# A change to a kernel

A Trainium2 kernel in Tile for eight cores. Each change is traced through the code before it is run; then its result is given, and at the end why.

## The inputs

From the reference program:

~~~python
kernel_name = 'mk_adj_resnorm_d2_adj_256_572df4'
def setup_float32(seed: int = 0):
    np.random.seed(seed)
    _w = jnp.asarray
    def _rec_inputs():
        import jax
        import jax.numpy as jnp
        _gk = jax.random.key(0)
        x = -0.0002928 + 1 * jax.random.normal(jax.random.fold_in(_gk, 1), (16, 1024, 256), jnp.float32)
        _a = jax.random.bernoulli(jax.random.fold_in(_gk, 2), 0.015625, (1024, 1024))
        _a = jnp.logical_or(_a, jnp.swapaxes(_a, -1, -2))
        _a = jnp.logical_or(_a, jnp.eye(1024, dtype=bool))
        _af = _a.astype(jnp.float32)
        _af = _af * jax.random.uniform(jax.random.fold_in(_gk, 3), (1024, 1024), jnp.float32, 0.05, 5.06092)
        adj = _af
        return x, adj
    x, adj = _rec_inputs()
    def _L0_gnn_setup():
        import jax, jax.numpy as jnp
        import numpy as np
        HEADS = 4
        key = jax.random.key(0)
        k1, k2, k3 = jax.random.split(key, 3)
        B, N, C = (16, 1024, 256)
        x = jax.random.normal(k1, (B, N, C), dtype=jnp.float32)
        para = jnp.ones((1, C, 32, 32), dtype=jnp.float32)
        adj = jax.random.normal(k2, (N, N), dtype=jnp.float32)
        kv_w = jax.random.normal(k3, (C, 2 * C), dtype=jnp.float32) * 0.02
        return {'x': x, 'para': para, 'adj': adj, 'kv_w': kv_w}
    _L0_gnn_all = _L0_gnn_setup()
    _L0_gnn_in = {k: v for k, v in _L0_gnn_all.items() if k in ('para', 'kv_w', )}
    del _L0_gnn_all
    def _L1_gnn_setup():
        import jax, jax.numpy as jnp
        import numpy as np
        N = 6890
        B = 32
        IN_DIM = 256
        HID_DIM = 128
        def _make_adj(key):
            a = jax.random.uniform(key, (N, N), dtype=jnp.float32)
            a = (a < 0.001).astype(jnp.float32)
            a = jnp.maximum(a, a.T)
            deg = jnp.sum(a, axis=1, keepdims=True)
            return a / jnp.maximum(deg, 1.0)
        def _graph_conv(x, adj, w_loop, w_neigh, b):
            loop = jnp.einsum('bnd,dh->bnh', x, w_loop)
            neigh = jnp.einsum('nm,bmh->bnh', adj, jnp.einsum('bnd,dh->bnh', x, w_neigh))
            return loop + neigh + b
        key = jax.random.key(0)
        k = jax.random.split(key, 8)
        s1 = 1.0 / np.sqrt(IN_DIM)
        s2 = 1.0 / np.sqrt(HID_DIM)
        return {'x': jax.random.normal(k[0], (B, N, IN_DIM), dtype=jnp.float32), 'adj': _make_adj(k[1]), 'w1_loop': jax.random.normal(k[2], (IN_DIM, HID_DIM), dtype=jnp.float32) * s1, 'w1_neigh': jax.random.normal(k[3], (IN_DIM, HID_DIM), dtype=jnp.float32) * s1, 'b1': jnp.zeros((HID_DIM,), dtype=jnp.float32), 'w2_loop': jax.random.normal(k[4], (HID_DIM, IN_DIM), dtype=jnp.float32) * s2, 'w2_neigh': jax.random.normal(k[5], (HID_DIM, IN_DIM), dtype=jnp.float32) * s2, 'b2': jnp.zeros((IN_DIM,), dtype=jnp.float32)}
    _L1_gnn_all = _L1_gnn_setup()
    _L1_gnn_in = {k: v for k, v in _L1_gnn_all.items() if k in ('w1_loop', 'w1_neigh', 'b1', 'w2_loop', 'w2_neigh', 'b2', )}
    del _L1_gnn_all
    return {
        "x": x,
        "adj": adj,
        "L0_gnn_para": _L0_gnn_in["para"],
        "L0_gnn_kv_w": _L0_gnn_in["kv_w"],
        "L1_gnn_w1_loop": _L1_gnn_in["w1_loop"],
        "L1_gnn_w1_neigh": _L1_gnn_in["w1_neigh"],
        "L1_gnn_b1": _L1_gnn_in["b1"],
        "L1_gnn_w2_loop": _L1_gnn_in["w2_loop"],
        "L1_gnn_w2_neigh": _L1_gnn_in["w2_neigh"],
        "L1_gnn_b2": _L1_gnn_in["b2"],
    }
def setup_inputs():
    return {k: jnp.asarray(v).astype(jnp.bfloat16) for k, v in setup_float32(0).items()}
~~~

## The kernel

This version passes the check below. Parts that the changes do not touch are left out, as marked.

~~~python
import concourse.bass as bass
import concourse.tile as tile
from concourse import mybir
from concourse.libnrt import (
    PhysicalAddress,
    get_dma_mask_from_physical,
    logical_to_physical_core_id,
)
from concourse.masks import make_identity
_N_CORES = 8
F32 = mybir.dt.float32
BF16 = mybir.dt.bfloat16
# ... lines 13 to 15 left out
NB = 2
N = 1024
C = 256
REC_LO = 1e-30
REC_HI = 1e26
def input_shard_spec():
    return {"x": (("core_a", "core_b", "hbm"), None, None)}
# ... lines 23 to 48 stand in the diff
    out = outs[0]
    kscale = (1.0 + 1e-06) / (8.0 + 1e-06)
    from contextlib import ExitStack
# ... lines 52 to 58 stand in the diff
        x_nat = [keep.tile([128, 8, C], BF16, name=f"xn{b}") for b in range(NB)]
        adj_n = keep.tile([128, 8, N], BF16, name="adj_n")
        adjT = keep.tile([128, 8, N], BF16, name="adjT")
        para = const.tile([128, 2, N], BF16, name="para")
        kvw = const.tile([128, 2, 2 * C], BF16, name="kvw")
        w1n = const.tile([128, 2, 128], BF16, name="w1n")
        w1l = const.tile([128, 2, 128], BF16, name="w1l")
        w2n = const.tile([128, C], BF16, name="w2n")
        w2l = const.tile([128, C], BF16, name="w2l")
        b1b = const.tile([128, 1], BF16, name="b1b")
        b1 = const.tile([128, 1], F32, name="b1")
        b2p = const.tile([128, C], BF16, name="b2p")
        ones = const.tile([128, 128], BF16, name="ones")
        ident = const.tile([128, 128], BF16, name="ident")
# ... lines 73 to 82 stand in the diff
        nc.sync.dma_start_transpose(out=xT[1][:], in_=x[1])
        nc.sync.dma_start(out=x_nat[1][:], in_=x[1].rearrange("(t p) c -> p t c", p=128))
        nc.vector.memset(ones[:], 1.0)
        nc.gpsimd.memset(mhalf[:], -0.5)
        make_identity(nc, ident[:])
        nc.sync.dma_start(out=w1n[:], in_=ins["L1_gnn_w1_neigh"][:, :].rearrange("(k p) m -> p k m", p=128))
        nc.sync.dma_start(out=w1l[:], in_=ins["L1_gnn_w1_loop"][:, :].rearrange("(k p) m -> p k m", p=128))
        nc.sync.dma_start(out=w2n[:], in_=ins["L1_gnn_w2_neigh"][:, :])
        nc.sync.dma_start(out=w2l[:], in_=ins["L1_gnn_w2_loop"][:, :])
        nc.sync.dma_start(out=b1b[:], in_=ins["L1_gnn_b1"][:].unsqueeze(1))
        nc.gpsimd.memset(b2p[:], 0.0)
        nc.sync.dma_start(out=b2p[0:1, :], in_=ins["L1_gnn_b2"][:].unsqueeze(0))
        nc.gpsimd.tensor_copy(out=b1[:], in_=b1b[:])
        nc.sync.dma_start_transpose(out=adjT[:], in_=adj[:, :])
        c_bc = [keep.tile([128, 512 if b == 0 else N], F32, name=f"cbc{b}") for b in range(NB)]
        nbias = [keep.tile([128, 8], F32, name=f"nb{b}") for b in range(NB)]
# ... lines 99 to 105 stand in the diff
        wgp = ctx.enter_context(tc.sbuf_pool(name="wgp", bufs=9))
        pp = ctx.enter_context(tc.sbuf_pool(name="pp", bufs=17))
# ... lines 108 to 114 stand in the diff
            if eng == "a":
                nc.scalar.activation(out=out, in_=in_, func=ACT.Copy)
# ... lines 117 to 162 stand in the diff
            if h is None:
                nc.scalar.activation(out=th[:].rearrange("p a m -> p (a m)"), in_=c_bc[b][:], func=ACT.Tanh,
                                     bias=nbias[b][:, u:u + 1], scale=1.0 / 512.0)
                aj = adj_n[:, u, :].rearrange("p (a m) -> p a m", a=2)
            else:
                src = cps[b][:, 0:512] if h == 0 else c_bc[b][:]
                for j in range(2):
                    nc.scalar.activation(out=th[:, j, :], in_=src, func=ACT.Tanh,
                                         bias=nbias[b][:, 2 * u + j:2 * u + j + 1], scale=1.0 / 512.0)
                aj = adj_n[:, 2 * u:2 * u + 2, h * 512:(h + 1) * 512]
            thi = th[:].bitcast(mybir.dt.uint16)
            nc.vector.tensor_scalar(out=thi, in0=thi, scalar1=0x7FFF, scalar2=None, op0=ALU.bitwise_and)
            if sub_eng == "p":
                nc.gpsimd.tensor_scalar(out=th[:], in0=th[:], scalar1=1.0, scalar2=-1.0, op0=ALU.mult, op1=ALU.add)
            else:
                nc.vector.tensor_scalar(out=th[:], in0=th[:], scalar1=1.0, scalar2=None, op0=ALU.subtract)
            g = wgp.tile([128, 2, 512], BF16, name="wgt")
            nc.vector.tensor_tensor(out=g[:], in0=th[:], in1=aj, op=ALU.mult)
            for j in range(2):
                if h is None:
                    wg[b, j, u] = g[:, j, :]
                else:
                    wg[b, h, 2 * u + j] = g[:, j, :]
# ... lines 186 to 220 stand in the diff
                nc.tensor.matmul(s[:, i, :], lhsT=kT[b][i * 64:(i + 1) * 64, pr, mt * 128:(mt + 1) * 128],
                                 rhs=qT[b][i * 64:(i + 1) * 64, pr, h * 512:(h + 1) * 512], start=True, stop=True)
# ... lines 223 to 250 stand in the diff
            mv = l1.tile([128, n, 2], F32, name="mv" + tag, bufs=4)
            rs = l1.tile([128, n], F32, name="rs" + tag, bufs=4)
            for j in range(n):
                nc.vector.bn_stats(out=st[:, j, :], in_=src[:, j0 + j, :])
            for j in range(n):
                nc.vector.bn_aggr(out=mv[:, j, :], in_=st[:, j, :])
            ve = l1.tile([128, n], F32, name="ve" + tag, bufs=4)
            nc.vector.tensor_scalar(out=ve[:], in0=mv[:, :, 1], scalar1=float(eps), scalar2=None, op0=ALU.add)
            nc.gpsimd.tensor_tensor(out=rs[:], in0=ve[:], in1=mhalf[:, 0:n], op=ALU.pow)
            return mv, rs
        y3 = {}
        t1 = {}
        yT = {}
        hT = {}
        uT = {}
        def l1_tiles(b):
            if b not in yT:
                yT[b] = l1.tile([128, 2, N], BF16, name="yT", bufs=2)
                t1[b] = l1.tile([128, 8, 128], BF16, name="t1", bufs=2)
                hT[b] = l1.tile([128, N], BF16, name="h1T", bufs=2)
                uT[b] = l1.tile([128, N], BF16, name="uT", bufs=2)
                for h in range(2):
# ... lines 273 to 279 stand in the diff
                add_eng.tensor_tensor(out=p[:, j0:j1, :], in0=p[:, j0:j1, :], in1=x_nat[b][:, h * 4 + j0:h * 4 + j1, :],
                                      op=ALU.add)
                mv, rs = ln_stats(p, j0, j1, 1e-5, "a%d" % step_)
                y = l1.tile([128, step_, C], BF16, name="y%d" % step_, bufs=2 if tail else 1)
# ... lines 284 to 289 stand in the diff
                        nc.tensor.transpose(w[:, ct, j * 128:(j + 1) * 128], y[:, j, ct * 128:(ct + 1) * 128], ident[:])
# ... lines 291 to 297 stand in the diff
                    for k in range(2):
# ... lines 299 to 386 stand in the diff
            cnt = l1.tile([128, 1], F32, name="cnt", bufs=2)
            cb = l1.tile([128, 1], BF16, name="cb", bufs=2)
            ci = l1.tile([128, 1], mybir.dt.int32, name="ci", bufs=2)
            rv = recs[b][:].rearrange("p a c -> p (a c)")
            nc.vector.tensor_scalar(out=ok[:], in0=rv, scalar1=REC_LO, scalar2=None, op0=ALU.is_ge)
            nc.vector.scalar_tensor_tensor(out=ok2[:], in0=rv, scalar=REC_HI, in1=ok[:], op0=ALU.is_le, op1=ALU.mult)
            nc.vector.tensor_reduce(out=cnt[:], in_=ok2[:], op=ALU.add, axis=mybir.AxisListType.X)
# ... lines 394 to 398 left out
        def fallback(b, ci):
            ET = mybir.EngineType
            val = nc.values_load(ci[0:1, 0:1], engines=[ET.PE, ET.Activation, ET.DVE, ET.Pool], min_val=0, max_val=4096)
            with tc.If(val < 4096):
                for h in range(2):
                    fp = l1.tile([128, 4, C], BF16, name="fp", bufs=1)
                    for j in range(4):
# ... lines 406 to 412 stand in the diff
                                                 rhs=kT[b][i * 64:(i + 1) * 64, pr, hh * 512:(hh + 1) * 512],
                                                 start=True, stop=True)
# ... lines 415 to 422 stand in the diff
                                                 accum_out=den[:])
                            nc.vector.reciprocal(out=den[:], in_=den[:])
                            wt = wtile([128, 8, 128], BF16)
                            for mt in range(8):
                                nc.tensor.transpose(wt[:, mt, :], fe[:, mt * 128:(mt + 1) * 128], ident[:])
                            ft = scb[:, N:2 * N].rearrange("p (t c) -> p t c", t=8)
                            nc.vector.tensor_copy(out=ft, in_=wt[:])
                            wo = wtile([128, 64])
                            for mt in range(8):
                                nc.tensor.matmul(wo[:], lhsT=ft[:, mt, :], rhs=vA[b][:, mt, hd, 0:64],
                                                 start=(mt == 0), stop=(mt == 7))
# ... lines 434 to 456 stand in the diff
            state["n"] += 1
            lo, hi = t0 * 128, (t0 + nt) * 128
            sv = stage[:, b, lo * C:hi * C]
            ov = out[:, :, :].rearrange("(r b) n c -> b r n c", b=2)[b]
            nc.sync.dma_start(out=ov[0, lo:hi].rearrange("(t p) c -> p t c", p=128), in_=o[:])
            for arm in tc.SwitchCoreId([mybir.EngineType.Pool], n=256):
                par = arm.node_id_4 & 1
                rank = arm.logical % 8
                base = arm.logical % 128 - rank
                root = logical_to_physical_core_id(base, par, trn_type="TRN2")
                if rank == 0:
                    if not state["entered"]:
                        cc.wait_entry_barrier(synchronizes=[stage[:]])
                    total = 0
                    for r in range(1, 8):
                        ps = logical_to_physical_core_id(base + r, par, trn_type="TRN2")
                        total += get_dma_mask_from_physical(ps, root).bit_count()
                    cc.wait_inc(sem, total, acquire=[sv])
                else:
                    pa = PhysicalAddress.from_phys(root, node_id=arm.node_id_4)
                    cc.remote_dma(sv[rank].rearrange("(t p c) -> p t c", p=128, c=C), o[:], remote_sem=sem,
                                  pid=pa.pnc, routing_id=pa.rid,
                                  dma_engine_mask=get_dma_mask_from_physical(arm.pa.phys, root))
            state["entered"] = True
            with tc.If(pid == 0):
                nc.sync.dma_start(out=ov[1:8, lo:hi].rearrange("r (p f) c -> p r (f c)", p=128),
                                  in_=sv[1:8].rearrange("r (p f) -> p r f", p=128))
# ... lines 484 to 540 stand in the diff
~~~

## The check

Each version is built for the chip and then run in the instruction-level simulator with its race detector on. The run must end, and the outputs must be finite and agree with the reference within bounds. A version can fail by a data race, a semaphore race, a deadlock, NaN or inf, wrong values, a read of memory that it has not written, or a refusal by the build. The simulator fills memory that was never written with NaN and refuses most reads of bytes that still belong to an earlier tile. Tile gives a tile its slot at its first write; tiles of one tag take their slots in the order in which the code first writes them, while other ready work may be reordered; a deadlock over slots is found when the kernel is built.

## Change 1, to the kernel above

~~~diff
--- before.py
+++ after.py
@@ -23,26 +23,43 @@
 class Background:
     def __init__(self):
         self.gens = []
-    def push(self, gen, front=False):
-        if front:
-            self.gens.insert(0, gen)
-        else:
-            self.gens.append(gen)
-    def run(self, budget):
-        spent = 0
-        while self.gens and spent < budget:
-            try:
-                spent += next(self.gens[0])
-            except StopIteration:
-                self.gens.pop(0)
+        self.ready = {}
+        self.t = 0.0
+        self.hold = None
+    def push(self, gen):
+        self.gens.append(gen)
+        self.ready[id(gen)] = self.t
+    def _advance(self, gen):
+        try:
+            kind, ns = next(gen)
+        except StopIteration:
+            self.gens.remove(gen)
+            self.hold = None
+            return
+        if kind != "gap":
+            self.t += ns
+        self.hold = gen if kind == "hold" else None
+        self.ready[id(gen)] = self.t + (ns if kind == "gap" else 0)
+    def fill(self, until):
+        while self.t < until:
+            gen = self.hold or next((g for g in self.gens if self.ready[id(g)] <= self.t), None)
+            if gen is None:
+                return
+            self._advance(gen)
     def finish(self, gen):
         while gen in self.gens:
-            try:
-                next(self.gens[0])
-            except StopIteration:
-                self.gens.pop(0)
+            ready = [g for g in self.gens if self.ready[id(g)] <= self.t]
+            if self.hold:
+                self._advance(self.hold)
+            elif gen in ready:
+                self._advance(gen)
+            elif ready:
+                self._advance(ready[0])
+            else:
+                self.t = min(self.ready[id(g)] for g in self.gens)
     def flush(self):
-        self.run(1e18)
+        while self.gens:
+            self.finish(self.gens[0])
 def kernel(tc: tile.TileContext, ins: dict, outs: list) -> None:
     nc = tc.nc
     x, adj = ins["x"], ins["adj"]
@@ -52,7 +69,9 @@
     with ExitStack() as ctx:
         const = ctx.enter_context(tc.sbuf_pool(name="const", bufs=1))
         keep = ctx.enter_context(tc.sbuf_pool(name="keep", bufs=1))
-        psum = ctx.enter_context(tc.psum_pool(name="psum", bufs=2))
+        psum = ctx.enter_context(tc.psum_pool(name="psum", bufs=3))
+        ctx.enter_context(tc.manual_schedule(engines={mybir.EngineType.PE}))
+        bg = Background()
         pid = nc.sync.partition_id()
         nc.scalar.preload_act_table(ACT.Exp)
         xT = [keep.tile([128, 2, N], BF16, name=f"xT{b}") for b in range(NB)]
@@ -73,10 +92,10 @@
         mhalf = const.tile([128, 8], F32, name="mhalf")
         adj_v = adj[:, :].rearrange("(t p) m -> p t m", p=128)
         nc.sync.dma_start_transpose(out=xT[0][:], in_=x[0])
+        nc.sync.dma_start(out=kvw[:], in_=ins["L0_gnn_kv_w"][:, :].rearrange("(k p) m -> p k m", p=128))
         for t in range(0, 8, 4):
             nc.sync.dma_start(out=adj_n[:, t:t + 4, 0:512], in_=adj_v[:, t:t + 4, 0:512])
         nc.sync.dma_start(out=x_nat[0][:], in_=x[0].rearrange("(t p) c -> p t c", p=128))
-        nc.sync.dma_start(out=kvw[:], in_=ins["L0_gnn_kv_w"][:, :].rearrange("(k p) m -> p k m", p=128))
         pv_ = ins["L0_gnn_para"][:, :, :, :].rearrange("a (k p) h w -> p (a k) (h w)", p=128)
         nc.sync.dma_start(out=para[:], in_=pv_)
         nc.sync.dma_start(out=adj_n[:, :, 512:1024], in_=adj_v[:, :, 512:1024])
@@ -99,7 +118,7 @@
         kT = [keep.tile([128, 2, N], BF16, name=f"kT{b}") for b in range(NB)]
         qT = [keep.tile([128, 2, N], BF16, name=f"qT{b}") for b in range(NB)]
         vA = [keep.tile([128, 8, 4, 65], BF16, name=f"vA{b}") for b in range(NB)]
-        recs = [keep.tile([128, 4, 8], F32, name=f"recs{b}") for b in range(NB)]
+        recs = [keep.tile([128, 8, 4], F32, name=f"recs{b}") for b in range(NB)]
         for b in range(NB):
             nc.gpsimd.memset(vA[b][:, :, :, 64:65], 1.0)
         ph = ctx.enter_context(tc.sbuf_pool(name="ph", bufs=2))
@@ -108,7 +127,7 @@
         l1 = ctx.enter_context(tc.sbuf_pool(name="l1", bufs=1))
         stage = nc.dram_tensor("stage", [8, NB, N * C], BF16)
         def wtile(shape, dt=F32):
-            return psum.tile(shape, dt, tag="w", name="w")
+            return psum.tile(shape, dt, tag="w", name="w", bufs=2)
         def stile(shape):
             return psum.tile(shape, F32, tag="s", name="s")
         def evac(eng, out, in_):
@@ -117,46 +136,48 @@
             else:
                 nc.vector.tensor_copy(out=out, in_=in_)
         cps = {}
-        def cstats(b):
+        def nb_part(b):
             w2 = wtile([128, 8])
             for t in range(8):
                 for k in range(2):
                     nc.tensor.matmul(w2[:, t:t + 1], lhsT=xT[b][:, k, t * 128:(t + 1) * 128], rhs=ones[:, 0:1],
                                      start=(k == 0), stop=(k == 1))
             nc.vector.tensor_scalar(out=nbias[b][:], in0=w2[:], scalar1=-1.0 / 512.0, scalar2=None, op0=ALU.mult)
-            yield 500
-            w = wtile([128, N])
+        def c_part(b, h, w):
+            for k in range(2):
+                nc.tensor.matmul(w, lhsT=ones[:], rhs=xT[b][:, k, h * 512:(h + 1) * 512], start=(k == 0), stop=(k == 1))
+        def cstats(b):
+            nb_part(b)
+            yield "pe", 500
             for h in range(2):
-                for k in range(2):
-                    nc.tensor.matmul(w[:, h * 512:(h + 1) * 512], lhsT=ones[:], rhs=xT[b][:, k, h * 512:(h + 1) * 512],
-                                     start=(k == 0), stop=(k == 1))
-            if b == 0:
-                cps[0] = w
-                nc.vector.tensor_copy(out=c_bc[b][:], in_=w[:, 512:1024])
-            else:
-                nc.vector.tensor_copy(out=c_bc[b][:], in_=w[:])
-            yield 1050
-        def kproj(b, eng, tile_of):
+                w = wtile([128, 512])
+                c_part(b, h, w[:])
+                nc.vector.tensor_copy(out=c_bc[b][:, h * 512:(h + 1) * 512], in_=w[:])
+                yield "pe", 525
+        def k_part(b, kc, h, w):
+            for k in range(2):
+                nc.tensor.matmul(w, lhsT=kvw[:, k, kc * 128:(kc + 1) * 128], rhs=xT[b][:, k, h * 512:(h + 1) * 512],
+                                 start=(k == 0), stop=(k == 1))
+        def v_part(b, t, w):
+            for k in range(2):
+                nc.tensor.matmul(w, lhsT=xT[b][:, k, t * 128:(t + 1) * 128], rhs=kvw[:, k, C:2 * C],
+                                 start=(k == 0), stop=(k == 1))
+        def v_evac(b, t0, t1_, w, eng):
+            evac(eng, vA[b][:, t0:t1_, :, 0:64], w.rearrange("p t (h d) -> p t h d", h=4))
+        def kproj(b):
             for kc in range(2):
-                w = tile_of([128, N])
-                for k in range(2):
-                    for h in range(2):
-                        nc.tensor.matmul(w[:, h * 512:(h + 1) * 512], lhsT=kvw[:, k, kc * 128:(kc + 1) * 128],
-                                         rhs=xT[b][:, k, h * 512:(h + 1) * 512], start=(k == 0), stop=(k == 1))
-                evac(eng, kT[b][:, kc, :], w[:])
-                yield 1050
-        def vproj(b, eng):
-            for g in range(2):
-                w = wtile([128, 4, C])
-                for j in range(4):
-                    t = g * 4 + j
-                    for k in range(2):
-                        nc.tensor.matmul(w[:, j, :], lhsT=xT[b][:, k, t * 128:(t + 1) * 128],
-                                         rhs=kvw[:, k, C:2 * C], start=(k == 0), stop=(k == 1))
-                    if j == 1:
-                        yield 525
-                evac(eng, vA[b][:, g * 4:(g + 1) * 4, :, 0:64], w[:].rearrange("p t (h d) -> p t h d", h=4))
-                yield 525
+                for h in range(2):
+                    w = wtile([128, 512])
+                    k_part(b, kc, h, w[:])
+                    evac("v", kT[b][:, kc, h * 512:(h + 1) * 512], w[:])
+                    yield "pe", 525
+        def vproj(b):
+            for g in range(4):
+                w = wtile([128, 2, C])
+                for j in range(2):
+                    v_part(b, g * 2 + j, w[:, j, :])
+                v_evac(b, g * 2, g * 2 + 2, w[:], "v")
+                yield "pe", 525
         wg = {}
         def wg_unit(b, h, u, sub_eng):
             th = ph.tile([128, 2, 512], F16, name="th", bufs=3)
@@ -186,35 +207,38 @@
         def wg_units(b, h, sub_eng):
             for u in range(8 if h is None else 4):
                 wg_unit(b, h, u, sub_eng)
-                yield 500
+                act(1100)
+                yield "gap", 1500
+        def g_evac(b, h, ct, w):
+            tmp = ph.tile([128, 512], BF16, name="gtmp", bufs=2)
+            nc.vector.tensor_tensor(out=tmp[:], in0=w, in1=para[:, ct, h * 512:(h + 1) * 512], op=ALU.mult)
+            nc.vector.tensor_scalar(out=qT[b][:, ct, h * 512:(h + 1) * 512], in0=tmp[:], scalar1=-1.0, scalar2=0.0,
+                                    op0=ALU.mult, op1=ALU.max)
         def gpart(b, h):
-            w = wtile([128, 2, 512])
+            for ct in range(2):
+                w = wtile([128, 512])
+                for t in range(8):
+                    nc.tensor.matmul(w[:], lhsT=x_nat[b][:, t, ct * 128:(ct + 1) * 128], rhs=wg[b, h, t],
+                                     start=(t == 0), stop=(t == 7))
+                    if t % 2:
+                        yield "hold", 525
+                g_evac(b, h, ct, w[:])
             for t in range(8):
-                g = wg.pop((b, h, t))
-                for ct in range(2):
-                    nc.tensor.matmul(w[:, ct, :], lhsT=x_nat[b][:, t, ct * 128:(ct + 1) * 128], rhs=g,
-                                     start=(t == 0), stop=(t == 7))
-                yield 525
-            tmp = ph.tile([128, 2, 512], BF16, name="gtmp", bufs=1)
-            for ct in range(2):
-                nc.vector.tensor_tensor(out=tmp[:, ct, :], in0=w[:, ct, :], in1=para[:, ct, h * 512:(h + 1) * 512], op=ALU.mult)
-                nc.vector.tensor_scalar(out=qT[b][:, ct, h * 512:(h + 1) * 512], in0=tmp[:, ct, :], scalar1=-1.0, scalar2=0.0,
-                                        op0=ALU.mult, op1=ALU.max)
-            yield 0
-        def interleave(a, b_):
-            done = object()
-            while True:
-                u = next(a, done)
-                v = next(b_, done) if (u is not done) else done
-                if u is done:
-                    break
-                yield (u if u is not done else 0) + (v if v is not done else 0)
-            yield from b_
+                wg.pop((b, h, t))
+            flags.add(("g", b, h))
         def chain(*gens):
             for g in gens:
                 yield from g
+        flags = set()
+        def after(f0, f1, gen):
+            while f0 not in flags or f1 not in flags:
+                yield "gap", 300
+            yield from gen
         pre = {}
         Pt = {}
+        sched = {"act": 0.0, "done": []}
+        def act(ns):
+            sched["act"] = max(sched["act"], bg.t) + ns
         def step(b, h, pr, mt):
             s = stile([128, 2, 512])
             for i in range(2):
@@ -223,28 +247,31 @@
             p = pp.tile([128, 2, 512], BF16, name="p")
             nc.scalar.activation(out=p[:], in_=s[:], func=ACT.Exp, scale=float(kscale))
             Pt[b, h, pr, mt] = p
+            bg.t += 263 if mt % 2 == 0 else 480
+            sched["act"] = max(sched["act"], bg.t + 150) + 904
+            sched["done"].append(sched["act"])
         def pre_tile(b, h):
             if (b, h) not in pre:
                 pre[b, h] = l1.tile([128, 4, C], BF16, name="pre", bufs=2)
             return pre[b, h]
-        def pv_norm(b, h, pr, w, j0, j1):
-            wv = w[:, j0:j1, 0:130].rearrange("p t (h d) -> p t h d", d=65)
-            rec = recs[b][:, h * 2 + pr, j0 * 2:j1 * 2].rearrange("p (t h) -> p t h", h=2)
-            nc.vector.reciprocal(out=rec, in_=wv[:, :, :, 64])
-            nc.vector.tensor_tensor(
-                out=pre_tile(b, h)[:, j0:j1, pr * 128:(pr + 1) * 128].rearrange("p t (h d) -> p t h d", d=64),
-                in0=wv[:, :, :, 0:64], in1=rec.unsqueeze(3).to_broadcast([128, j1 - j0, 2, 64]), op=ALU.mult)
+        def pv_norm(b, h, pr, i, w, j0, j1):
+            rec = recs[b][:, (h * 2 + pr) * 2 + i, j0:j1]
+            nc.vector.reciprocal(out=rec, in_=w[:, j0:j1, 64])
+            c0 = pr * 128 + i * 64
+            nc.vector.tensor_tensor(out=pre_tile(b, h)[:, j0:j1, c0:c0 + 64], in0=w[:, j0:j1, 0:64],
+                                    in1=rec.unsqueeze(2).to_broadcast([128, j1 - j0, 64]), op=ALU.mult)
         def pv(b, h, pr):
-            w = wtile([128, 4, 256])
+            yield "gap", 1300
             ps = [Pt.pop((b, h, pr, mt)) for mt in range(8)]
-            for j in range(4):
-                for i in range(2):
+            for i in range(2):
+                w = wtile([128, 4, 65])
+                for j in range(4):
                     for mt in range(8):
-                        nc.tensor.matmul(w[:, j, i * 65:(i + 1) * 65], lhsT=ps[mt][:, i, j * 128:(j + 1) * 128],
+                        nc.tensor.matmul(w[:, j, :], lhsT=ps[mt][:, i, j * 128:(j + 1) * 128],
                                          rhs=vA[b][:, mt, pr * 2 + i, :], start=(mt == 0), stop=(mt == 7))
-                yield 600
-            pv_norm(b, h, pr, w, 0, 4)
-            yield 0
+                    yield "hold", 290
+                pv_norm(b, h, pr, i, w, 0, 4)
+            flags.add(("pv", b, h, pr))
         def ln_stats(src, j0, j1, eps, tag):
             n = j1 - j0
             st = l1.tile([128, n, 6], F32, name="st" + tag, bufs=4)
@@ -273,7 +300,9 @@
                     y3[b, h] = l1.tile([128, 4, C], BF16, name="y3", bufs=4)
         def l1_front(b, h, p, tail=False):
             l1_tiles(b)
+            p = pre_tile(b, h) if p is None else p
             step_ = 2 if tail else 4
+            ys = {}
             for j0 in range(0, 4, step_):
                 j1 = j0 + step_
                 add_eng = nc.vector if tail else nc.gpsimd
@@ -284,6 +313,11 @@
                 for j in range(step_):
                     nc.vector.tensor_scalar(out=y[:, j, :], in0=p[:, j0 + j, :], scalar1=mv[:, j, 0:1], scalar2=rs[:, j:j + 1],
                                             op0=ALU.subtract, op1=ALU.mult)
+                ys[j0] = y
+            yield "gap", 8000
+            for j0 in range(0, 4, step_):
+                j1 = j0 + step_
+                y = ys[j0]
                 w = wtile([128, 2, step_ * 128], BF16)
                 for ct in range(2):
                     for j in range(step_):
@@ -291,7 +325,10 @@
                 n0 = (h * 4 + j0) * 128
                 evac("a" if tail else "v", yT[b][:, :, n0:n0 + step_ * 128], w[:])
                 nc.gpsimd.tensor_scalar(out=y3[b, h][:, j0:j1, :], in0=y[:], scalar1=3.0, scalar2=0.0, op0=ALU.mult, op1=ALU.add)
-                yield 150 * step_
+                yield "pe", 150 * step_
+            yield "gap", 1500
+            for j0 in range(0, 4, step_):
+                j1 = j0 + step_
                 w = wtile([128, step_, 128])
                 for j in range(step_):
                     t = h * 4 + j0 + j
@@ -299,88 +336,87 @@
                         nc.tensor.matmul(w[:, j, :], lhsT=yT[b][:, k, t * 128:(t + 1) * 128], rhs=w1n[:, k, :],
                                          start=(k == 0), stop=(k == 1))
                 evac("v", t1[b][:, h * 4 + j0:h * 4 + j1, :], w[:])
-                yield 150 * step_
-        h1w = {}
-        def l1_mid_a(b):
-            w = wtile([128, N])
-            h1w[b] = w
-            for h in range(2):
-                for mt in range(4):
-                    nc.tensor.matmul(w[:, h * 512:(h + 1) * 512], lhsT=t1[b][:, mt, :], rhs=adjT[:, mt, h * 512:(h + 1) * 512],
-                                     start=(mt == 0), stop=False)
-                    yield 262
-                if h == 0:
-                    for k in range(2):
-                        nc.tensor.matmul(w[:, 0:512], lhsT=w1l[:, k, :], rhs=yT[b][:, k, 0:512], start=False, stop=False)
-                    yield 525
-        def l1_mid_b(b, tail):
-            w = h1w[b]
-            for h in range(2):
-                if h == 1:
-                    for k in range(2):
-                        nc.tensor.matmul(w[:, 512:1024], lhsT=w1l[:, k, :], rhs=yT[b][:, k, 512:1024], start=False, stop=False)
-                    yield 525
-                for mt in range(4, 8):
-                    nc.tensor.matmul(w[:, h * 512:(h + 1) * 512], lhsT=t1[b][:, mt, :], rhs=adjT[:, mt, h * 512:(h + 1) * 512],
-                                     start=False, stop=(mt == 7))
-                    yield 262
-            hn = l1.tile([128, 8, 128], BF16, name="h1n", bufs=1)
-            for h in range(2):
-                sl = slice(h * 512, (h + 1) * 512)
-                if tail and h == 0:
-                    nc.scalar.activation(out=hT[b][:, sl], in_=w[:, sl], func=ACT.Relu, bias=b1[:, 0:1])
-                else:
-                    nc.vector.tensor_scalar(out=hT[b][:, sl], in0=w[:, sl], scalar1=b1[:, 0:1], scalar2=0.0,
-                                            op0=ALU.add, op1=ALU.max)
-                wt = wtile([128, 4, 128], BF16)
-                for j in range(4):
-                    t = h * 4 + j
-                    nc.tensor.transpose(wt[:, j, :], hT[b][:, t * 128:(t + 1) * 128], ident[:])
-                evac("a" if tail and h else "v", hn[:, h * 4:(h + 1) * 4, :], wt[:])
-                yield 300
-            w = wtile([128, N])
-            for h in range(2):
-                for mt in range(8):
-                    nc.tensor.matmul(w[:, h * 512:(h + 1) * 512], lhsT=hn[:, mt, :], rhs=adjT[:, mt, h * 512:(h + 1) * 512],
-                                     start=(mt == 0), stop=(mt == 7))
-                    yield 262
-                evac("a" if tail else "v", uT[b][:, h * 512:(h + 1) * 512], w[:, h * 512:(h + 1) * 512])
-        zt = {}
-        def z_pre(b, h):
-            w = zt[b, h]
+                yield "pe", 150 * step_
+            flags.add(("front", b, h))
+            yield "gap", 1300
+        def h1_a(b, h, w):
+            for mt in range(4):
+                nc.tensor.matmul(w, lhsT=t1[b][:, mt, :], rhs=adjT[:, mt, h * 512:(h + 1) * 512],
+                                 start=(mt == 0), stop=False)
+                yield "hold", 263
+            if h == 0:
+                for k in range(2):
+                    nc.tensor.matmul(w, lhsT=w1l[:, k, :], rhs=yT[b][:, k, 0:512], start=False, stop=False)
+                yield "hold", 525
+        def h1_b(b, h, w):
+            if h == 1:
+                for k in range(2):
+                    nc.tensor.matmul(w, lhsT=w1l[:, k, :], rhs=yT[b][:, k, 512:1024], start=False, stop=False)
+                yield "hold", 525
+            for mt in range(4, 8):
+                nc.tensor.matmul(w, lhsT=t1[b][:, mt, :], rhs=adjT[:, mt, h * 512:(h + 1) * 512],
+                                 start=False, stop=(mt == 7))
+                yield "hold", 263
+        def h1_relu(b, h, w, eng):
+            sl = slice(h * 512, (h + 1) * 512)
+            if eng == "a":
+                nc.scalar.activation(out=hT[b][:, sl], in_=w, func=ACT.Relu, bias=b1[:, 0:1])
+            else:
+                nc.vector.tensor_scalar(out=hT[b][:, sl], in0=w, scalar1=b1[:, 0:1], scalar2=0.0, op0=ALU.add, op1=ALU.max)
+        hn = {}
+        def h1_tr(b, h, eng):
+            if b not in hn:
+                hn[b] = l1.tile([128, 8, 128], BF16, name="h1n", bufs=2)
+            wt = wtile([128, 4, 128], BF16)
             for j in range(4):
                 t = h * 4 + j
-                if j % 2 == 0:
-                    nc.tensor.matmul(w[:, j:j + 2, :], lhsT=ones[:], rhs=b2p[:].unsqueeze(1).to_broadcast([128, 2, C]),
-                                     start=True, stop=False)
-                nc.tensor.matmul(w[:, j, :], lhsT=hT[b][:, t * 128:(t + 1) * 128], rhs=w2l[:], start=False, stop=False)
-        def l1_back(b, h, tail=False):
-            w = zt[b, h]
-            step_ = 2 if tail else 4
-            for j0 in range(0, 4, step_):
-                j1 = j0 + step_
-                for j in range(j0, j1):
-                    t = h * 4 + j
-                    nc.tensor.matmul(w[:, j, :], lhsT=uT[b][:, t * 128:(t + 1) * 128], rhs=w2n[:], start=False,
-                                     stop=(j % 2 == 1))
-                yield 150 * step_
-                r = l1.tile([128, step_, C], F32, name="r%d" % step_, bufs=2 if tail else 1)
-                nc.vector.scalar_tensor_tensor(out=r[:], in0=w[:, j0:j1, :], scalar=0.0, in1=y3[b, h][:, j0:j1, :],
-                                               op0=ALU.max, op1=ALU.add)
-                mv, rs = ln_stats(r, 0, step_, 4e-5, "b%d" % step_)
-                o = l1.tile([128, step_, C], BF16, name="o%d" % step_, bufs=4 if tail else 2)
+                nc.tensor.transpose(wt[:, j, :], hT[b][:, t * 128:(t + 1) * 128], ident[:])
+            evac(eng, hn[b][:, h * 4:(h + 1) * 4, :], wt[:])
+            yield "pe", 280
+        def u_part(b, h, eng):
+            w = wtile([128, 512])
+            for mt in range(8):
+                nc.tensor.matmul(w[:], lhsT=hn[b][:, mt, :], rhs=adjT[:, mt, h * 512:(h + 1) * 512],
+                                 start=(mt == 0), stop=(mt == 7))
+                yield "hold", 263
+            evac(eng, uT[b][:, h * 512:(h + 1) * 512], w[:])
+        def l1_mid(b):
+            for h in range(2):
+                w = wtile([128, 512])
+                yield from h1_a(b, h, w[:])
+                yield from h1_b(b, h, w[:])
+                h1_relu(b, h, w[:], "v")
+            yield "gap", 1300
+            for h in range(2):
+                yield from h1_tr(b, h, "v")
+            yield "gap", 1300
+            for h in range(2):
+                yield from u_part(b, h, "v")
+        zt = {}
+        def z_pre(b, t, w):
+            nc.tensor.matmul(w, lhsT=ones[:], rhs=b2p[:].unsqueeze(1).to_broadcast([128, 2, C]), start=True, stop=False)
+            for j in range(2):
+                nc.tensor.matmul(w[:, j, :], lhsT=hT[b][:, (t + j) * 128:(t + j + 1) * 128], rhs=w2l[:], start=False, stop=False)
+        def l1_back(b, t, w, tail=False):
+            for j in range(2):
+                nc.tensor.matmul(w[:, j, :], lhsT=uT[b][:, (t + j) * 128:(t + j + 1) * 128], rhs=w2n[:], start=False,
+                                 stop=(j == 1))
+            r = l1.tile([128, 2, C], F32, name="r", bufs=3)
+            nc.vector.scalar_tensor_tensor(out=r[:], in0=w, scalar=0.0, in1=y3[b, t // 4][:, t % 4:t % 4 + 2, :],
+                                           op0=ALU.max, op1=ALU.add)
+            mv, rs = ln_stats(r, 0, 2, 4e-5, "b")
+            o = l1.tile([128, 2, C], BF16, name="o", bufs=4)
+            if tail:
+                nm = l1.tile([128, 2], F32, name="nm", bufs=4)
+                nc.vector.scalar_tensor_tensor(out=nm[:], in0=mv[:, :, 0], scalar=-1.0, in1=rs[:], op0=ALU.mult, op1=ALU.mult)
+            for j in range(2):
                 if tail:
-                    nm = l1.tile([128, step_], F32, name="nm", bufs=4)
-                    nc.vector.scalar_tensor_tensor(out=nm[:], in0=mv[:, :, 0], scalar=-1.0, in1=rs[:], op0=ALU.mult, op1=ALU.mult)
-                for j in range(step_):
-                    if tail:
-                        nc.scalar.activation(out=o[:, j, :], in_=r[:, j, :], func=ACT.Identity, scale=rs[:, j:j + 1],
-                                             bias=nm[:, j:j + 1])
-                    else:
-                        nc.vector.tensor_scalar(out=o[:, j, :], in0=r[:, j, :], scalar1=mv[:, j, 0:1], scalar2=rs[:, j:j + 1],
-                                                op0=ALU.subtract, op1=ALU.mult)
-                send(b, h * 4 + j0, step_, o)
-                yield 0
+                    nc.scalar.activation(out=o[:, j, :], in_=r[:, j, :], func=ACT.Identity, scale=rs[:, j:j + 1],
+                                         bias=nm[:, j:j + 1])
+                else:
+                    nc.vector.tensor_scalar(out=o[:, j, :], in0=r[:, j, :], scalar1=mv[:, j, 0:1], scalar2=rs[:, j:j + 1],
+                                            op0=ALU.subtract, op1=ALU.mult)
+            send(b, t, 2, o)
         def guard(b):
             ok = l1.tile([128, 32], BF16, name="ok", bufs=2)
             ok2 = l1.tile([128, 32], BF16, name="ok2", bufs=2)
@@ -406,7 +442,7 @@
                         for hd in range(4):
                             pr, i = hd // 2, hd % 2
                             n0 = (h * 4 + j) * 128
-                            s = wtile([128, N])
+                            s = stile([128, N])
                             for hh in range(2):
                                 nc.tensor.matmul(s[:, hh * 512:(hh + 1) * 512],
                                                  lhsT=qT[b][i * 64:(i + 1) * 64, pr, n0:n0 + 128],
@@ -415,8 +451,8 @@
                             mx = l1.tile([128, 1], F32, name="fmx", bufs=1)
                             nc.vector.tensor_reduce(out=mx[:], in_=s[:], op=ALU.max, axis=mybir.AxisListType.X)
                             nc.vector.tensor_scalar(out=mx[:], in0=mx[:], scalar1=-float(kscale), scalar2=None, op0=ALU.mult)
-                            scr = l1.tile([128, 4, C], F32, name="r4", bufs=1)
-                            scb = scr[:].rearrange("p a c -> p (a c)").bitcast(BF16)
+                            scr = l1.tile([128, 2 * N], BF16, name="scr", bufs=1)
+                            scb = scr[:]
                             fe = scb[:, 0:N]
                             den = l1.tile([128, 1], F32, name="fden", bufs=1)
                             nc.scalar.activation(out=fe, in_=s[:], func=ACT.Exp, scale=float(kscale), bias=mx[:, 0:1],
@@ -434,23 +470,19 @@
                             nc.vector.tensor_scalar(out=fp[:, j, hd * 64:(hd + 1) * 64], in0=wo[:], scalar1=den[:, 0:1],
                                                     scalar2=None, op0=ALU.mult)
                     drain(l1_front(b, h, fp))
-                drain(l1_mid_a(b))
-                drain(l1_mid_b(b, False))
-                if (b, 0) in zt:
-                    for h in range(2):
-                        z_pre(b, h)
+                drain(l1_mid(b))
         def l1_rest(b):
-            yield from l1_mid_a(b)
-            yield from l1_mid_b(b, False)
+            yield from l1_mid(b)
             ci = guard(b)
-            yield 50
+            yield "gap", 2500
             fallback(b, ci)
-            for h in range(2):
-                zt[b, h] = wtile([128, 4, C])
-                z_pre(b, h)
-                yield 1200
-                yield from l1_back(b, h)
-        cc = ctx.enter_context(tc.collective(replica_groups=[list(range(8))], shared_outs=[stage[:]], sems=6))
+            for t in range(0, 8, 2):
+                w = wtile([128, 2, C])
+                z_pre(b, t, w[:])
+                yield "hold", 525
+                l1_back(b, t, w[:])
+                yield "pe", 263
+        cc = ctx.enter_context(tc.collective(replica_groups=[list(range(8))], shared_outs=[stage[:]], sems=8))
         state = {"entered": False, "n": 0}
         def send(b, t0, nt, o):
             sem = cc.sems[state["n"]]
@@ -484,57 +516,98 @@
         def drain(g):
             for _ in g:
                 pass
-        bg = Background()
+        junk = const.tile([128, 512], BF16, name="junk")
+        nc.vector.memset(junk[:], 1.0)
         wm = stile([128, N])
-        for i in range(9):
-            nc.tensor.matmul(wm[:, 0:128], lhsT=ones[:], rhs=ones[:], start=True, stop=True)
-        drain(cstats(0))
-        drain(interleave(wg_units(0, 0, "v"), kproj(0, "a", stile)))
-        drain(gpart(0, 0))
-        gA = chain(interleave(vproj(0, "v"), wg_units(0, 1, "v")), gpart(0, 1))
-        gB = chain(cstats(1), interleave(wg_units(1, None, "p"), chain(kproj(1, "v", wtile), vproj(1, "v"))), gpart(1, 0))
-        gC = gpart(1, 1)
+        def warm(n):
+            for _ in range(n):
+                nc.tensor.matmul(wm[:, 0:256], lhsT=junk[:, 0:128], rhs=junk[:, 0:256], start=True, stop=True)
+        warm(15)
+        wc = stile([128, N])
+        cps[0] = wc
+        c_part(0, 0, wc[:, 0:512])
+        nb_part(0)
+        c_part(0, 1, wc[:, 512:1024])
+        warm(4)
+        nc.vector.tensor_copy(out=c_bc[0][:], in_=wc[:, 512:1024])
+        wk = [None, None]
+        for kc in range(2):
+            wk[kc] = stile([128, N])
+            for h in range(2):
+                k_part(0, kc, h, wk[kc][:, h * 512:(h + 1) * 512])
+        for u in range(4):
+            wg_unit(0, 0, u, "v")
+        for kc in range(2):
+            evac("a", kT[0][:, kc, :], wk[kc][:])
+        wgs = [wtile([128, 512]) for _ in range(2)]
+        wv = [None, None]
+        for u in range(4):
+            for t in (2 * u, 2 * u + 1):
+                for ct in range(2):
+                    nc.tensor.matmul(wgs[ct][:], lhsT=x_nat[0][:, t, ct * 128:(ct + 1) * 128], rhs=wg[0, 0, t],
+                                     start=(t == 0), stop=(t == 7))
+            if u == 3:
+                break
+            if u >= 1:
+                wv[u - 1] = stile([128, 4, C])
+                for j in range(4):
+                    v_part(0, (u - 1) * 4 + j, wv[u - 1][:, j, :])
+        for ct in range(2):
+            g_evac(0, 0, ct, wgs[ct][:])
+        for g in range(2):
+            v_evac(0, g * 4, g * 4 + 4, wv[g][:], "a")
+        gA = chain(wg_units(0, 1, "v"), gpart(0, 1))
+        gB = chain(cstats(1), wg_units(1, None, "p"), gpart(1, 0))
+        gB2 = chain(kproj(1), vproj(1))
+        gC = after(("g", 1, 0), ("g", 1, 0), gpart(1, 1))
         bg.push(gA)
-        need = {(0, 1, 0): gA, (1, 0, 0): gB, (1, 1, 0): gC}
+        need = {(0, 1, 0): [gA], (1, 0, 0): [gB, gB2], (1, 1, 0): [gC]}
         order = [(b, h, pr) for b in range(NB) for h in range(2) for pr in range(2)]
         last = order[-1]
         for (b, h, pr) in order:
-            if (b, h, pr) in need:
-                bg.finish(need[b, h, pr])
-            if (b, h, pr) == last:
-                bg.flush()
+            for g in need.get((b, h, pr), []):
+                bg.finish(g)
             for mt in range(8):
                 step(b, h, pr, mt)
-                bg.run(950)
+                if mt % 2:
+                    bg.fill(max(sched["done"][-2], bg.t + 1500))
             if (b, h, pr) != last:
                 bg.push(pv(b, h, pr))
             if (b, h, pr) == (0, 0, 0):
                 bg.push(gB)
+                bg.push(gB2)
             if pr == 1 and (b, h) != (1, 1):
-                bg.push(l1_front(b, h, pre_tile(b, h)))
+                bg.push(after(("pv", b, h, 0), ("pv", b, h, 1), l1_front(b, h, None)))
             if (b, h, pr) == (0, 1, 1):
                 bg.push(gC)
-                bg.push(l1_rest(0))
-            if (b, h, pr) == (1, 0, 1):
-                bg.push(l1_mid_a(1))
+                bg.push(after(("front", 0, 0), ("front", 0, 1), l1_rest(0)))
         bg.flush()
         b, h, pr = last
-        w = wtile([128, 4, 256])
         ps = [Pt.pop((b, h, pr, mt)) for mt in range(8)]
+        wl = [wtile([128, 4, 65]) for _ in range(2)]
         for mt in range(8):
-            for j in range(4):
-                for i in range(2):
-                    nc.tensor.matmul(w[:, j, i * 65:(i + 1) * 65], lhsT=ps[mt][:, i, j * 128:(j + 1) * 128],
-                                     rhs=vA[b][:, mt, pr * 2 + i, :], start=(mt == 0 and i == 0 and j % 2 == 0),
-                                     stop=(mt == 7 and i == 1 and j % 2 == 1))
+            for i in range(2):
+                for j in range(4):
+                    nc.tensor.matmul(wl[i][:, j, :], lhsT=ps[mt][:, i, j * 128:(j + 1) * 128],
+                                     rhs=vA[b][:, mt, pr * 2 + i, :], start=(mt == 0 and j == 0), stop=(mt == 7 and j == 3))
         for j0 in (0, 2):
-            pv_norm(b, h, pr, w, j0, j0 + 2)
-        drain(l1_front(1, 1, pre_tile(1, 1), tail=True))
+            for i in range(2):
+                pv_norm(b, h, pr, i, wl[i], j0, j0 + 2)
+        wh = stile([128, N])
+        for h in range(2):
+            drain(h1_a(1, h, wh[:, h * 512:(h + 1) * 512]))
+        drain(l1_front(1, 1, None, tail=True))
+        for h in range(2):
+            drain(h1_b(1, h, wh[:, h * 512:(h + 1) * 512]))
+            h1_relu(1, h, wh[:, h * 512:(h + 1) * 512], "va"[h])
         ci = guard(1)
-        drain(l1_mid_b(1, True))
-        for h in range(2):
-            zt[1, h] = stile([128, 4, C])
-            z_pre(1, h)
+        drain(h1_tr(1, 0, "v"))
+        drain(h1_tr(1, 1, "a"))
+        drain(u_part(1, 0, "a"))
+        drain(u_part(1, 1, "a"))
         fallback(1, ci)
-        drain(l1_back(1, 0, tail=True))
-        drain(l1_back(1, 1, tail=True))
+        zs = [stile([128, 4, C]) for _ in range(2)]
+        for t in range(0, 8, 2):
+            z_pre(1, t, zs[t // 4][:, t % 4:t % 4 + 2, :])
+        for t in range(0, 8, 2):
+            l1_back(1, t, zs[t // 4][:, t % 4:t % 4 + 2, :], tail=True)
~~~

### Trace

1. Hunks in order.
 - `Background` becomes a clocked scheduler with `ready`, `t` and `hold`.
 - PSUM pool: tag `s` gets 3 slots and `w` gets 2; PE is put under `manual_schedule`.
 - The `kvw` load moves up; `recs` becomes [128, 8, 4].
 - `cstats`, `kproj`, `vproj` and `gpart` are split into one-bank `w` tiles; `gtmp` gets bufs 2.
 - `pv` and `pv_norm` use [128, 4, 65] tiles, one per head.
 - `l1_front` is cut by gaps; `l1_mid` replaces `l1_mid_a/b`; `h1n` gets bufs 2.
 - `z_pre` and `l1_back` work on token pairs; tags `r` (3), `o` (4) and `scr`.
 - Fallback scores move to `stile`; sems go from 6 to 8.
 - The prologue, the main loop and the tail are rewritten.

2. PSUM. An `s` tile is 2·512·4 = 4096 B, two banks, times 3 = 6 banks. The largest `w` forms are [128,512] F32, [128,2,256] F32, [128,4,128] F32, BF16 [128,2,512] and BF16 [128,8,128], each 2048 B, one bank. Two make 2 banks. The total is 8 of 8 with nothing over. No `wtile` keeps a two-bank shape; fallback's [128, N] scores are now `stile`.

3. SBUF bytes per partition. Keep: 8192+8192+16384+16384+6144+64+8192+8192+8320+256 = 80320. Const: about 10300 with `junk` 1024. `wgp` 18432, `pp` 34816, `ph` 8192. and the rest stand; `l1`: pre 4096, yT 8192, t1, h1T and uT 12288, y3 8192, y4 and y2 4096, h1n 4096, r 6144, o 4096, scr 4096, fp 2048, small tiles about 2700, so about 60000. The sum is near 212100 against about 212800.

4. Step 3's margin is tight, so the growth decides. Removed: r4 4096, r2 4096, o4 4096, o2 4096, h1n 2048, gtmp 2048, making 20480. Added: r 6144, scr 4096, o 4096, h1n 4096, gtmp 2048, junk 1024, making 21504. Re-adding `l1` gives 4096+8192+12288+8192+4096+4096+6144+4096+4096+2048 = 57344 plus about 2700. The total is 80320+10300+18432+34816+8192+60044 = 212104, about 0.7 KiB under. Small stat tags shrink (`stb4`/`stb2` merge), so it fits on printed sizes.

5. Prologue `s` slots: `wm`, `wc` and `wk[0]` take three. `wk[1]` needs `wm`, whose last write is `warm(4)`, before it in PE order. `wv[0]` needs `wc`, read by the four `wg_unit(0,0,u)` and the `c_bc` copy, all traced earlier and needing no later PE work. `wv[1]` needs `wk[0]`, evacuated before. The `w` tag has `w2` then the two `wgs`; the third waits for nothing later. No cycle.

6. Initialisation. `junk` is memset before `warm`. `c_bc[0]` is 512 wide and takes half 1; half 0 comes from `cps[0][:, 0:512]`. `cstats` runs only for b=1, with a 1024-wide `c_bc[1]`. Outside the prologue, `wg[b,h,t]` is read in `gpart` and popped afterwards; the 8 tiles of b=1 fit 9 `wgt` slots.

7. Written bits. In `pv`, groups of one bank run in sequence, each finished before the next start clears the bits. In the last pv, `start` is set only at mt=0, j=0; j=1..3 find clear bits and overwrite, then add, as the Trainium skill's PSUM page allows for disjoint columns. `wl[0]` and `wl[1]` sit in different banks. `z_pre` starts with a 512-column matmul covering the pair, and nothing else starts in that bank before `l1_back`. `wh` halves are different banks, so h1_a of h=1 leaves h=0's partial sum alone.

8. `recs` index: (h·2+pr)·2+i runs 0..7, columns j0:j1 in 0..4; all 32 are written before `guard`. For b=0, `front` flags follow both pv flags of each h. Tail `guard(1)` follows the last `pv_norm`.

9. Sends: 4 pairs per batch, 8 in all, n = 0..7, sems=8. `o` is [128,2,C]; sv is 65536 elements = 128·512 on both sides. Each send has its own semaphore.

10. `pp` has 17 slots. Could pv(k) be traced so late that PE stalls? Exp 17 would block, and three `s` slots let PE go to step 20, so pv(k) must be traced before mt=4 of segment k+2. pv(0,0,0) precedes `gB`. Estimating the clock, pv(1,0,1) runs in the first fill of (1,1,0). No estimated case exceeds the bound.

11. `y4` has one slot, and `l1_front` now holds `y` across `yield "gap", 8000`. `fallback(0)` inside `tc.If` also writes a `y4`. If front(1,0) has written its `y` and its transposes are traced after the If, the If cannot obtain the slot and the build finds a cycle. Does the clock allow it? front(1,0) can write at X, in the 1300 gap after h1. It is ready at X+8000. `l1_rest` then spends 1300+560+1300+4208+2500 = 9868 plus step time before fallback.

12. The transposes therefore usually get a window of about 1900 inside the guard gap. A `hold` of pv(1,1,0), 2320 long, may fill that window if u_part ends before X+8000. A hand estimate puts u_part's end near X+7700, within its own error. The margin is narrow and this stays open.

13. Tail. `fallback(1)` uses `y4` while only `y2` tiles were live. `wh` is last read by relu before it, and `zs` is written after. `hn[1]` is rewritten in order. `finish` and `flush` always advance `t` to a ready generator, so the trace itself ends.

14. Forecast. Values, banks, flags and semaphores close on printed lines. The riskiest new access is fallback's `y4` write against front(1,0)'s held tile; it is kept clear by the 8000 gap ending before the 9868 path. A slip there would show as a slot deadlock at build. SBUF space is a lesser risk. A pass is somewhat likelier.

Verdict before the run: it passes the check (chance of passing: 60 in 100).

### Result

The version deadlocked.

~~~text
concourse.bass_interp.DeadlockException: Deadlock detected!
Tile y4_2030 (needed by I-1533, BassTileConditionalBlock from kernel.py::438) is waiting for a slot of tag 'y4' (without tag= or offset=, a tile's tag is its name) of pool 'l1' (bufs=1); all of that tag's slots are held by y4_1424.
If the tiles on a line above must be live at the same time, raise bufs= for their tag or give some of them another tag.
Core 0, ins I-2635, InstMatmult from kernel.py::397 deadlocked waiting for instruction I-1533, BassTileConditionalBlock from kernel.py::438 to start in instruction I-2635
Core 0, ins I-2635, InstMatmult from kernel.py::397 deadlocked waiting for instruction I-2625, InstMatmult from kernel.py::379 to start in instruction I-2635
Core 0, ins I-2636, InstMatmult from kernel.py::399 deadlocked waiting for instruction I-2589, InstTensorScalarPtr from kernel.py::365 to complete in instruction I-2636
Core 0, ins I-2636, InstMatmult from kernel.py::399 deadlocked waiting for instruction I-2635, InstMatmult from kernel.py::397 to start in instruction I-2636
Core 0, ins I-2636, InstMatmult from kernel.py::399 deadlocked waiting for instruction I-2625, InstMatmult from kernel.py::379 to start in instruction I-2636
Core 0, ins I-2637, InstMatmult from kernel.py::399 deadlocked waiting for instruction I-2589, InstTensorScalarPtr from kernel.py::365 to complete in instruction I-2637
Core 0, ins I-2637, InstMatmult from kernel.py::399 deadlocked waiting for instruction I-2635, InstMatmult from kernel.py::397 to start in instruction I-2637
Core 0, ins I-2637, InstMatmult from kernel.py::399 deadlocked waiting for instruction I-2636, InstMatmult from kernel.py::399 to start in instruction I-2637
Core 0, ins I-2637, InstMatmult from kernel.py::399 deadlocked waiting for instruction I-2625, InstMatmult from kernel.py::379 to start in instruction I-2637
Core 0, ins I-2638, InstMatmult from kernel.py::402 deadlocked waiting for instruction I-2623
~~~

## Trying a fix

Step 11 found this: y4_2030 is the tile of `fallback(0)` inside I-1533, and y4_1424 is the one front(1,0) holds, its transposes traced after the If. A repair can free the If of `y4`; `tail=True` there takes the two existing `y2` slots.

~~~diff
--- before.py
+++ after.py
@@ -470,5 +470,5 @@
                             nc.vector.tensor_scalar(out=fp[:, j, hd * 64:(hd + 1) * 64], in0=wo[:], scalar1=den[:, 0:1],
                                                     scalar2=None, op0=ALU.mult)
-                    drain(l1_front(b, h, fp))
+                    drain(l1_front(b, h, fp, tail=True))
                 drain(l1_mid(b))
         def l1_rest(b):
~~~

With `tail=True` the fallback writes two `y2` tiles per h, for which `bufs=2` suffices. No generator in flight holds `y2`: the tail front first uses it after `fallback(0)` and reads it out before `fallback(1)`. The `a2` statistics tags also exist, so no SBUF is added. The remaining risks are the tight SBUF total and a deadlock or late p tile that the slot fault hid; these weigh moderately. Chance of passing: 75 in 100.

The patched version passed the check.

The run confirms that the If no longer lacks a slot, and no check reported a second fault; the patched version was not run on a chip. The patch cures the fault and keeps the 8000 gap. It gives up four-tile batches in the fallback: the sum moves to VectorE, the `yT` copy to ScalarE. A second `y4` slot would need 2048 B against step 4's 0.7 KiB. The messages do not print which generator holds y4_1424, but the code leaves only one. `l1_rest(0)` starts after both `front` flags of batch 0, which are set after the reads of their `y`; the front of (1, 1) writes only `y2`; and `bg.flush()` has ended every background generator before `fallback(1)`. So the waiting If is that of `fallback(0)`, and the front of (1, 0) holds the tile.

## Why change 1 failed

A block under `tc.If` is scheduled as one unit, so a bufs=1 tag of which it writes a new tile must be free before it starts. PE keeps code order under `tc.manual_schedule(engines={mybir.EngineType.PE})`, so a reader traced after the block cannot free that slot first. Before change 1 no yield separated the write of `y` from its transposes and `y3` copy, so no If could be traced between them.

On a chip. The build stops while the instructions are being ordered, so no program exists and nothing reaches a chip.

The trace in hindsight. Step 11 found the mechanism. Steps 12 and 14 lost it. Step 11 let batch 1's front write only in the first 1300 gap and counted 9868 from there to the fallback. That sum is right, but the start was assumed.

Two later gaps stand in the printed code. From the gap after `h1_tr`, 1300 + 4208 + 2500 = 8008 remain. From `yield "gap", 2500` after `guard`, about 2500 on that clock remain, plus any overrun by a hold or by steps already under way, far below 8000. Which gap the run used is not shown.

The 8000 is also only a minimum. `fill` takes the first ready generator, and `l1_rest(0)` is pushed before that front, so it wins when both are ready. Step 12 left the matter open, yet step 14 said it was "kept clear by the 8000 gap ending before the 9868 path". No printed line orders the two generators. The patched version does not order them either; it removes the tag that they shared.

Step 10 likewise rests on a clock estimate. The patched version adds no tag to the byte totals of steps 3 and 4.

To carry over. When a change puts a yield between a tile's write and its last read, list every generator that may run in that gap and look for writes of the same tag that could need more slots than its `bufs=` gives, above all inside a `tc.If` that uses an engine kept in code order. Give the tag enough slots, give one of the writers another tag, or order the two by a flag or other code dependence; an estimate of the scheduler's clock is no such ordering.
